# A change to a kernel

A Trainium2 kernel in raw Bass. Each change is traced through the code before it is run; then its result is given, and at the end why.

## The inputs

From the reference program:

~~~python
kernel_name = 'mk_seq_postln_d1_jaxref_r4_3487b8'
~~~

The reference program's inputs, by name, type and shape:

~~~text
L0_attn_x: float32 [8, 512, 256]
L0_attn_c_attn_w: float32 [768, 256]
L0_attn_c_attn_b: float32 [768]
L0_attn_q2l_w: float32 [32, 16]
L0_attn_q2l_b: float32 [32]
L0_attn_kv2l_w: float32 [32, 16]
L0_attn_kv2l_b: float32 [32]
L0_attn_l2o_w: float32 [16, 32]
L0_attn_l2o_b: float32 [16]
L0_attn_wqk_w: float32 [32, 32]
L0_attn_wqk_b: float32 [32]
L0_attn_cproj_w: float32 [256, 256]
L0_attn_cproj_b: float32 [256]
L0_ffn_norm_g: float32 [256]
L0_ffn_norm_b: float32 [256]
L0_ffn_slot_g: float32 [256]
L0_ffn_slot_b: float32 [256]
L0_ffn_scale: float32 [1]
L0_ffn_slot_embeds: float32 [16, 64, 256]
L0_ffn_Wg: float32 [16, 256, 512]
L0_ffn_bg: float32 [16, 512]
L0_ffn_Wu: float32 [16, 256, 512]
L0_ffn_bu: float32 [16, 512]
L0_ffn_Wd: float32 [16, 512, 256]
L0_ffn_bd: float32 [16, 256]
~~~

## The kernel

This version passes the check below. Parts that the changes do not touch are left out, as marked.

~~~python
import concourse.bass as bass
from concourse import mybir
B, T, C = 8, 512, 256
H, HD, L = 16, 16, 32
E, S, F, DO = 16, 64, 512, 256
P = 128
GH = P // L
G = H // GH
NT = T // P
NC = C // P
NS = E * S // P
NF = F // P
NP = E // 2
TERMS = 3
KS_ROWS = TERMS * L
EPS = 1e-5
SCALE = float(L) ** -0.5
MASKED = -1e30
RSQRT_MAGIC = 1597463007.0
NEWTON = 3
RING = 3
QUAD = 4
GROUP_SLOTS = 8
SPAN = G * GROUP_SLOTS
MAX_UNITS = ((0, 0, 4), (1, 0, 4), (2, 0, 2), (2, 2, 2), (3, 0, 2), (3, 2, 2))
EXP_UNITS = ((0, 0, 2), (0, 2, 2), (1, 0, 2), (1, 2, 2), (2, 0, 4), (3, 0, 4))
EXP_LAST = (1, 3, 4, 5)
STACK = tuple((n, h) for n in range(TERMS) for h in range(GH))
STACK_SHARES = (STACK[0::2], STACK[1::2])
SHARED_STACKS = 1
ROPE_TURNED = (("sin", 0, 0),)
EARLY_FILLERS = 8
FILLERS = {("lat", 0, 0): 4}
PV_WITH = (1, 1, 3, 3)
UNIT_SLOTS = GROUP_SLOTS / len(MAX_UNITS)
PE_AT = {"lat": -20.25, "wqk": -9.25, "max": 0.0, "neg": 11.0, "exp": 13.25, "v": 14.55, "pv": 15.75, "yT": 28.75, "yTT": 53.5, "cproj": 58.5, "wv": -10.384, "seT": 5.624}
ACT_AT = {"stack": -9.0, "xth": -30.5, "lat": -22.0, "khi": -12.85, "qhi": -9.58, "neg": 9.57, "exp": 11.74, "y": 22.25, "yTT": 52.85, "apply": 76.25, "wlat": -30.402, "senorm": -2.024, "seT": 7, "seh": 9.429}
DVE_AT = {"xtl": -32.0, "blat": -28.9, "kvrows": -28.8, "slotg": -28.781, "shuffle": -21.3, "cos": -17.25, "qlo": -10.0, "max": -3.11, "negmax": 6.05, "v": 11.5, "yT": 26.15, "cproj": 55.1, "ln": 56.75, "wlat": -30.314, "wv": -17.071, "sestat": -23.24, "sescale": -7.5, "sel": 9.985}
POOL_AT = {"sin": -26.06, "add": -23.69, "klo": -21.92, "mask": 2.69, "bias": 42.5}
SP_AT = {"xt": -52.5, "x": 28.5, "stack": -22.15, "store": 83.25}
PE_EARLY = {("lat", 0, 1): -11.099, ("lat", 0, 2): -6.473, ("lat", 0, 3): 2.93, ("wqk", 0, 0): -9.817, ("wqk", 0, 1): -5.784, ("wqk", 0, 2): 5.42, ("v", 0): 14.309}
ACT_EARLY = {("lat", 0, 1): -17.39, ("lat", 0, 2): -6.025, ("lat", 0, 3): 2.059, ("khi", 0, 0): -14.377, ("khi", 0, 1): -5.841, ("khi", 0, 2): 5.453, ("qhi", 0, 0): -13.3, ("qhi", 0, 1): -4.402, ("qhi", 0, 2): 4.692, ("xth", 1): 1.5, ("stack", 0, 0): -6.105}
DVE_EARLY = {("shuffle", 0, 0): -18.709, ("shuffle", 0, 1): -12.839, ("shuffle", 0, 2): -6.098, ("cos", 0, 0): -18.483, ("cos", 0, 1): -8.794, ("cos", 0, 2): 0.11, ("qlo", 0, 0): -11.852, ("qlo", 0, 1): -3.193, ("qlo", 0, 2): 3.507, ("xtl", 1): 0.126, ("v", 0): 11.369}
POOL_EARLY = {("sin", 0, 0): -27.356, ("sin", 0, 1): -14.142, ("sin", 0, 2): -12.276, ("add", 0, 0): -20.727, ("add", 0, 1): -14.137, ("add", 0, 2): -5.746, ("klo", 0, 0): -20.699, ("klo", 0, 1): -12.957, ("klo", 0, 2): -2.743}
SP_EARLY = {("stack", 0, 0): -23.836, ("stack", 0, 1): -10.032, ("stack", 0, 2): -1.655}
def order(at, front=(), last=(), join=(), early={}):
    todo = []
    def add(slot, step):
        todo.append((early.get(step, slot + at[step[0]]), len(todo), step))
    for b in range(B):
        for name in at:
# ... lines 52 to 66 left out
            elif name in ("seT", "seh", "sel"):
                for c in range(NC if b == 0 else 0):
                    add(0, (name, b, c))
            elif name not in ("wv", "wlat", "blat", "kvrows", "slotg", "senorm", "sestat", "sescale") or b == 0:
# ... lines 71 to 73 left out
    for w in range(-2, B):
        for name, ahead, *more in (last if w == B - 1 else front):
            b = ahead if name == "weight" else w + ahead
            if 0 <= b < B:
                left = join[n] if n < len(join) else 0
                while len(attention) > left:
                    steps.append(attention.pop(0))
# ... lines 81 to 97 left out
PE_FRONT = (
    ("sumT", -1, 1), ("topT", 0), ("c2", 0, 0), ("zT", 1), ("c2", 0, 1), ("topB", 0), ("sumB", -1, 1), ("slots", -1, 1), ("s1", 1, 0),
    ("c2", 0, 2), ("c2", 0, 3), ("s1", 1, 1), ("sumT", 0, 0), ("s1", 1, 2), ("s1", 1, 3), ("sumB", 0, 0), ("slots", 0, 0),
)
ACT_FRONT = (
    ("c2", 0, 0), ("c2", 0, 1), ("xn", 1), ("e", 0, 0), ("e", 0, 1), ("sumB", -1, 1), ("zh", 1), ("e", 0, 2), ("c2", 0, 2), ("s1", 1, 0),
    ("c2", 0, 3), ("e", 0, 3), ("s1", 1, 1), ("s1", 1, 2), ("s1", 1, 3), ("sumB", 0, 0),
)
DVE_FRONT = (
    ("sumT", -1, 1), ("topT", 0), ("zT", 1), ("sub", 0, 0), ("sub", 0, 1), ("xn", 1), ("sub", 0, 2), ("sub", 0, 3), ("slots", -1, 1),
    ("s1", 1, 0), ("s1", 1, 1), ("sumT", 0, 0), ("s1", 1, 2), ("s1", 1, 3), ("rows", 1), ("slots", 0, 0),
)
POOL_FRONT = (
    ("lo", 0, 0), ("lo", 0, 1), ("sum", 0, 0), ("lo", 0, 2), ("zl", 1), ("lo", 0, 3), ("sum", 0, 1),
)
SP_FRONT = (("c2", 0, 0), ("c2", 0, 1), ("slots", -1, 1), ("z", 2), ("slots", 0, 0), ("c2", 0, 2), ("c2", 0, 3))
PE_LAST = (
    ("topT", 0), ("c2", 0, 0), ("sumT", -1, 1), ("topB", 0), ("sumB", -1, 1), ("slots", -1, 1), ("c2", 0, 1), ("slots", 0, 0),
    ("sumT", 0, 0), ("slots", 0, 1), ("sumB", 0, 0), ("c2", 0, 2), ("sumT", 0, 1), ("c2", 0, 3), ("sumB", 0, 1),
)
ACT_LAST = (
    ("c2", 0, 0), ("e", 0, 0), ("e", 0, 1), ("sumB", -1, 1), ("e", 0, 2), ("c2", 0, 1), ("e", 0, 3), ("weight", 0, 1),
    ("weight", 0, 2), ("weight", 0, 3), ("early", 0), ("sumB", 0, 0), ("c2", 0, 2), ("late", 0), ("c2", 0, 3), ("sumB", 0, 1),
)
DVE_LAST = (
    ("topT", 0), ("sumT", -1, 1), ("sub", 0, 0), ("sub", 0, 1), ("sub", 0, 2), ("sub", 0, 3), ("slots", -1, 1), ("weight", 0, 1),
    ("sumT", 0, 0), ("weight", 0, 2), ("early", 0), ("slots", 0, 0), ("late", 0), ("sumT", 0, 1), ("slots", 0, 1),
)
POOL_LAST = (
    ("lo", 0, 0), ("lo", 0, 1), ("sum", 0, 0), ("lo", 0, 2), ("lo", 0, 3), ("sum", 0, 1),
)
SP_LAST = (("weight", 0, 1), ("weight", 0, 2), ("weight", 0, 3), ("early", 0, 0), ("slots", -1, 1), ("early", 0, 1), ("late", 0), ("slots", 0, 0),
           ("c2", 0, 0), ("c2", 0, 1), ("c2", 0, 2), ("c2", 0, 3), ("slots", 0, 1))
PE_JOIN = (20, 8, 4, 3, 1)
ACT_JOIN = (11, 7, 4, 2, 1, 1, 1, 1, 1, 1, 1, 1, 1, 1, 1, 1, 1, 1, 1, 1, 1, 1, 1, 1, 1, 1, 1, 1, 1, 1, 1, 1, 1, 1, 1, 1, 1)
DVE_JOIN = (5, 4, 4, 3, 2, 2)
SP_JOIN = (5, 4, 2, 2, 2, 2, 2, 2, 2, 2, 2, 1, 1, 1)
POOL_JOIN = ()
LAST_SLOTS = {("slots", B - 1, 0): 0, ("sumT", B - 1, 0): 1, ("slots", B - 1, 1): 2, ("sumB", B - 1, 0): 1, ("c2", B - 1, 2): 3, ("sumT", B - 1, 1): 1,
              ("c2", B - 1, 3): 3, ("sumB", B - 1, 1): 1}
PAIR_STEPS = ("lat", "max", "exp", "v", "yTT", "cproj", "wv", "seT", "zT", "s1", "topT", "topB", "sumT", "sumB", "c2", "slots")
MISC_STEPS = ("wqk", "neg", "yT")
def block_kernel(nc, a, out):
    f32, f32r, bf16, i32 = mybir.dt.float32, mybir.dt.float32r, mybir.dt.bfloat16, mybir.dt.int32
    ALU, ACT, AX = mybir.AluOpType, mybir.ActivationFunctionType, mybir.AxisListType
    pe_steps = order(PE_AT, PE_FRONT, PE_LAST, PE_JOIN, PE_EARLY)
    slot_of, turn_of, FILLS = fills(pe_steps)
    misc_no = {s: n for n, s in enumerate(s for s in pe_steps if s[0] in MISC_STEPS)}
    x1_dram = nc.dram_tensor("x1_dram", (B, P, NT * C), f32).ap()
    z_dram = nc.dram_tensor("z_dram", (B, P, NT * C), f32).ap()
    c2_dram = nc.dram_tensor("c2_dram", (B, P, NS * T), f32).ap()
    sl_dram = nc.dram_tensor("sl_dram", (E, P, NC, B, S), f32).ap()
    KB = 1024
    at = [(nc.sbuf_base + 63) // 64 * 64]
    def place(name, shape, dt, offset=None):
        size = 2 if dt == bf16 else 4
        for n in shape[1:]:
            size *= n
        size = (size + 31) // 32 * 32
        base = at[0] if offset is None else offset
        if offset is None:
            at[0] += size
        assert base + size <= nc.sbuf_usable_end, (name, base + size)
        return nc.alloc_sbuf_tensor_at(name, shape, dt, offset=base)
# ... lines 162 to 247 left out
    s1s, c1, dh, dl = [], [], [], []
    def rows_of(i):
        s1s.append(place(f"s1s{i}", [P, NT, E * S], f32))
        c1.append(place(f"c1{i}", [P, NT, E * S], f32))
    def dispatch_of(i):
        dh.append(place(f"dh{i}", [P, NT, 512], f32r))
        dl.append(place(f"dl{i}", [P, NT, 512], f32r))
# ... lines 255 to 257 left out
    e2 = [place(f"e2{i}", [P, 2, T], f32) for i in range(4)]
# ... lines 259 to 298 left out
    bdb = [place(f"bdb{i}", [P, DO], f32) for i in range(2)]
    c2 = [place(f"c2{i}", [P, NS, T], f32, raw_at[i]) for i in range(2)]
    y3 = [place(f"y3{i}", [P, NT, C], f32, hidden_at + i * 4 * KB) for i in range(2)]
    st3 = place("st3", [P, NT, 6], f32)
# ... lines 303 to 307 left out
    ring = [nc.alloc_psum_tensor(f"ring{r}", [P, 2, 512], f32) for r in range(RING)]
    tail = nc.alloc_psum_tensor("tail", [P, 2, 512], f32)
    misc, ybank = tail[:, 0, :], tail[:, 1, :]
    pairs = ring + [tail]
    sem = nc.alloc_semaphore
# ... lines 313 to 324 left out
    cosed, shuffled, sined, roped = sem("cosed"), sem("shuffled"), sem("sined"), sem("roped")
    q_high, k_high, k_low = sem("q_high"), sem("k_high"), sem("k_low")
    stacked = [sem(f"stacked{g}") for g in range(G)]
    max_placed = [sem(f"max_placed{g}") for g in range(G)]
    neg_ready = sem("neg_ready")
    masked = sem("masked")
    ln_ready, applied = sem("ln_ready"), sem("applied")
    x1_stored, z_stored = sem("x1_stored"), sem("z_stored")
    dve_chain = sem("dve_chain")
    z_loaded = [sem(f"z_loaded{i}") for i in range(2)]
    z_high, z_low, xn_high, xn_low = sem("z_high"), sem("z_low"), sem("xn_high"), sem("xn_low")
    s1_max, rows_ready = sem("s1_max"), sem("rows_ready")
    topped, shifted, e_made, d_low, summed = (sem(n) for n in ("topped", "shifted", "e_made", "d_low", "summed"))
    c2_stored, sl_stored = [sem(f"c2_stored{k}") for k in range(4)], [sem(f"sl_stored{h}") for h in range(2)]
    waited = sem("waited")
    w_loaded = [[sem(f"w_loaded{i}_{k}") for k in range(4)] for i in range(2)]
    bias_loaded = [sem(f"bias_loaded{i}") for i in range(2)]
    w_high, w_low, w_low_pool = sem("w_high"), sem("w_low"), sem("w_low_pool")
    early_high, early_loaded, wd_low = sem("early_high"), sem("early_loaded"), sem("wd_low")
    gated, hid_high, hid_low = sem("gated"), sem("hid_high"), sem("hid_low")
    down_filled, down_drained = sem("down_filled"), sem("down_drained")
    eo_placed = [sem(f"eo_placed{i}") for i in range(2)]
    c2_loaded = [[sem(f"c2_loaded{i}_{k}") for k in range(NS // 2)] for i in range(2)]
    x1_loaded = [sem(f"x1_loaded{i}") for i in range(2)]
    c2_used = sem("c2_used")
    acc_filled, acc_drained = [sem(f"acc_filled{i}") for i in range(2)], [sem(f"acc_drained{i}") for i in range(2)]
    scale_ready, out_ready = sem("scale_ready"), sem("out_ready")
    out_stored = [sem(f"out_stored{i}") for i in range(2)]
    def slot(step):
        return slot_of[step]
    def fill_count(step, done=1):
        return turn_of[step] + done
    def misc_count(step, done=1):
        return misc_no[step] + done
    def last_read(engine, g):
        read = ("exp", B - 1, g, len(EXP_UNITS) - 1)
        engine.wait_ge(pair_filled[slot(read)], fill_count(read))
    def stack_rows(engine, g, n, h):
        rows = slice(h * L, (h + 1) * L)
        parts = (slice(1, 3), slice(0, 4, 2), slice(1, 4, 2))[n]
        engine.dma_start(fp(qks[n * L:(n + 1) * L, g, :, h, :]), fp(stg[g % 2][rows, parts, :])).then_inc(stacked[g], 16)
    def group(b, g, done=1):
        return b * G + g + done
    def bcast(ap, shape):
        return ap.to_broadcast(shape)
    def heads_of(tile, heads, n):
        if heads == 2:
            return tile[:, :, 0:n]
        return tile[:, :, :].rearrange("p k s -> p (k s)")[:, 0:heads * n].rearrange("p (h n) -> p h n", n=n)
    FIRST_SPLITS = (1, 2, 3, 0)
    READY = (B - 1) * S
    GBD_DVE, LOW_DVE, BLAT_DVE, ROWS_DVE, STAT_DVE, WV_DVE = 1, 5, 9, 11, 15, 16
    SE_DVE = WV_DVE + 2 + 3 * NEWTON + 1
    MASK_READY, POOL_SETUP = 8, 10
    IN_LAT, IN_SMALL, IN_ROPE, IN_SG, IN_SE, IN_TAIL = 5, 7, 2, 3, 1, 4
    ATTN_CHAIN, COMBINE_CHAIN = G + G + 3 + 1 + 3 * NEWTON, 13
    CHAIN = B * ATTN_CHAIN + B * 2
    cos2, sin2 = (bcast(t[:, :].unsqueeze(1), [P, 2, T]) for t in (cos, sin))
    GU_FIRST = (slot(("slots", B - 1, 1)) + 1) % RING
    GU_FILLS = [len(range((r - GU_FIRST) % RING, 2 * NF, RING)) for r in range(RING)]
    gu_filled = [sem(f"gu_filled{r}") for r in range(RING)]
    gu_drained = [sem(f"gu_drained{r}") for r in range(RING)]
    def gu_slot(i, f):
        return (i * NF + f + GU_FIRST) % RING
    def gu_count(p, i, f, done=1):
        r = gu_slot(i, f)
        return p * GU_FILLS[r] + (i * NF + f) // RING + done
    acc = ((ring[gu_slot(1, 1)], tail), (ring[gu_slot(1, 2)], ring[gu_slot(1, 3)]))
    last_down = ring[gu_slot(1, 2)]
    EARLY = 3
    HALVES = (range(0, NT // 2), range(NT // 2, NT))
    def mm3(dst, lh, ll, rh, rl, first, last):
        nc.tensor.matmul(dst, lh, rh, start=first, stop=False)
        nc.tensor.matmul(dst, ll, rh, start=False, stop=False)
        return nc.tensor.matmul(dst, lh, rl, start=False, stop=last)
    def fp(ap):
        return ap.bitcast(f32)
    def first(p):
        return isinstance(p, int) and p == 0
    def apart(engine):
        engine.sem_inc(waited, 1)
    def repeat(engine, round_, n):
        round_(0)
        with engine.Fori(1, n) as i:
            round_(i)
    with nc.Block() as block:
        @block.sync
        def _(sp):
            def x_t(b):
                sp.dma_start(xt[b % 2][:, :, :], a["x_t"][b, :, :].rearrange("(c p) t -> p c t", p=P)).then_inc(xt_loaded[b % 2], 16)
# ... lines 415 to 423 left out
            sp.dma_start(l2b[:, :], a["l2o_bias"]).then_inc(in_small, 16)
            sp.dma_start(se[:, :, :], a["slots"].rearrange("(n p) d -> p n d", p=P)).then_inc(in_se, 16)
            x_t(1)
            sp.dma_start(cw[:, :, :], a["cproj_t"].rearrange("(c p) n -> p c n", p=P)).then_inc(in_tail, 16)
# ... lines 428 to 430 left out
            def load_z(b):
                sp.wait_ge(z_stored, (b + 1) * 16)
                sp.dma_start(z[b % 2][:, :, :], z_dram[b, :, :]).then_inc(z_loaded[b % 2], 16)
            def load_weight(p, i, k):
                e = 2 * p + i
                dst, src = (
                    (sl[i], sl_dram[e, :, :, :, :].rearrange("p c b s -> p c (b s)")),
                    (wg[i], a["wg"][e, :, :].rearrange("(c p) f -> p c f", p=P)),
                    (wu[i], a["wu"][e, :, :].rearrange("(c p) f -> p c f", p=P)),
                    (wd[i], a["wd"][e, :, :].rearrange("(c p) f -> p c f", p=P)),
                )[k]
                sp.dma_start(dst[:, :, :], src).then_inc(w_loaded[i][k], 16)
            def load_bias(p, i):
                e = 2 * p + i
                sp.dma_start(bias_e[i][:, :], a["bias_e"][e, :, :]).then_inc(bias_loaded[i], 16)
                sp.dma_start(bdb[i][:, :], bcast(a["bd"][e, :, :], [P, DO])).then_inc(bias_loaded[i], 16)
            for st in order(SP_AT, SP_FRONT, SP_LAST, SP_JOIN, SP_EARLY):
# ... lines 448 to 457 left out
                elif name == "stack":
# ... lines 459 to 461 left out
                    if b:
                        done = ("exp", b - 1, g, len(EXP_UNITS) - 1)
                        sp.wait_ge(pair_filled[slot(done)], fill_count(done))
                    for n, h in STACK_SHARES[0] if group(b, g, 0) < SHARED_STACKS else STACK:
                        stack_rows(sp, g, n, h)
                elif name == "store":
# ... lines 468 to 470 left out
                elif name == "z":
                    if b < 2:
                        for read in (("lat", B - 1, G - 1), ("v", B - 1)):
                            sp.wait_ge(pair_filled[slot(read)], fill_count(read))
                        load_z(b)
                    else:
                        sp.wait_ge(pair_filled[slot(("zT", b - 2))], fill_count(("zT", b - 2)))
                        sp.wait_ge(z_low, b - 1)
                        load_z(b)
                    if b == B - 1:
                        sp.wait_ge(x1_stored, B * 16)
                        for k in range(1, 4):
                            load_weight(0, 1, k)
                        for i in range(2):
                            load_bias(0, i)
                elif name == "c2":
                    n = st[2]
                    sp.wait_ge(pair_drained[slot(st)], fill_count(st))
                    sp.dma_start(c2_dram[b, :, 2 * n * T:2 * (n + 1) * T], c2s[n][:, :, :]).then_inc(c2_stored[n], 16)
                elif name == "early":
                    sp.wait_ge(sl_stored[0], (B - 1) * NC * 16)
                    e = st[2]
                    if e == 1:
                        sp.wait_ge(summed, 4 * b + 1)
                    sp.dma_start(sl[e][:, :, 0:READY], sl_dram[e, :, :, 0:B - 1, :].rearrange("p c b s -> p c (b s)")).then_inc((w_loaded[0][0], early_loaded)[e], 16)
                elif name == "late":
                    done = ("slots", B - 1, 0)
                    sp.wait_ge(pair_drained[slot(done)], fill_count(done))
                    sp.dma_start(sl[1][:, :, READY:], sls[0][:, :, S:2 * S]).then_inc(w_loaded[1][0], 16)
                elif name == "weight":
                    if st == ("weight", 0, 1):
                        read = ("s1", B - 1, NT - 1)
                        sp.wait_ge(pair_filled[slot(read)], fill_count(read))
                    load_weight(0, b, st[2])
                elif name == "slots":
                    h = st[2]
                    sp.wait_ge(pair_drained[slot(st)], fill_count(st))
                    for d in range(NC):
                        dst = sl_dram[h * (E // 2):(h + 1) * (E // 2), :, d, b, :].rearrange("e p s -> p e s")
                        sp.dma_start(dst, sls[h][:, d, :].rearrange("p (e s) -> p e s", s=S)).then_inc(sl_stored[h], 16)
            def reload(p, i):
                n = 2 * p + i
                for count, k in ((1, 0), (2, 1)):
                    sp.wait_ge(w_low, 3 if first(p) and i == 0 else 3 * n + count)
                    apart(sp)
                    load_weight(p + 1, i, k)
# ... lines 517 to 525 left out
            def place_eo(p, i):
                sp.wait_ge(down_drained, 2 * p + i + 1)
                apart(sp)
                for r in range(2):
                    sp.dma_start(eo[i * S:(i + 1) * S, p, r::2, :], est[i][r * S:(r + 1) * S, :, :]).then_inc(eo_placed[i], 16)
# ... lines 531 to 533 left out
            def pair(p):
                reload(p, 0)
                if not first(p):
                    place_eo(p - 1, 1)
                    load_bias(p, 1)
                reload(p, 1)
                place_eo(p, 0)
                load_bias(p + 1, 0)
            repeat(sp, pair, NP - 1)
            def load_c2(q, i, k):
                b = 2 * q + i
                sp.dma_start(c2[i][:, 2 * k:2 * k + 2, :], c2_dram[b, :, 2 * k * T:2 * (k + 1) * T].rearrange("p (n t) -> p n t", n=2)).then_inc(c2_loaded[i][k], 16)
            def load_x1(q, i):
                sp.dma_start(x1b[i][:, :, :], x1_dram[2 * q + i, :, :]).then_inc(x1_loaded[i], 16)
            def store(q, i, tiles=range(NT), part=0):
                b = 2 * q + i
                ts = slice(tiles[0], tiles[-1] + 1)
                sp.wait_ge(out_ready, b + part + 1)
                apart(sp)
                sp.dma_start(out[b, :, :].rearrange("(n p) c -> p n c", p=P)[:, ts, :], y3[i][:, ts, :]).then_inc(out_stored[i], 16)
            place_eo(NP - 2, 1)
            load_bias(NP - 1, 1)
            for i in range(2):
                if i == 0:
                    sp.wait_ge(w_low, 3 * (E - 1))
                    sp.wait_ge(w_low_pool, E - 2)
                else:
                    sp.wait_ge(gu_filled[gu_slot(0, NF - 1)], gu_count(NP - 1, 0, NF - 1))
                for k in range(NS // 2):
# ... lines 563 to 586 left out
        def _(pool):
# ... lines 588 to 591 left out
            nc.gpsimd.memset(zeros[:, :, :], 0.0).then_inc(pool_ready, 1)
            pool.wait_ge(pool_ready, 5)
            for m in (ident, identb):
                nc.gpsimd.affine_select(out=m[:, :], in_=m[:, :], compare_op=ALU.not_equal, fill=1.0, base=0,
                                        pattern=[[-1, P]], channel_multiplier=1).then_inc(pool_ready, 1)
            nc.gpsimd.affine_select(out=maskb[:, :, :], in_=maskb[:, :, :], compare_op=ALU.is_ge, fill=MASKED, base=0,
                                    pattern=[[0, GH], [-1, P]], channel_multiplier=1).then_inc(pool_ready, 1)
            pool.wait_ge(pool_ready, MASK_READY)
            nc.gpsimd.memset(va[:, :, :, HD:L], 1.0).then_inc(pool_ready, 1)
            pool.wait_ge(pool_ready, 9)
            nc.gpsimd.memset(fp(qks[KS_ROWS:KS_ROWS + 2, :, 1, :, :]), 1.0).then_inc(pool_ready, 1)
            pool.wait_ge(pool_ready, POOL_SETUP)
            pool.wait_ge(setup_dve, GBD_DVE)
            g3 = gbd[:, :].rearrange("p (h o) -> p h o", o=HD)
            nc.gpsimd.affine_select(out=g3, in_=g3, compare_op=ALU.is_ge, fill=0.0, base=0,
                                    pattern=[[-HD, P // HD], [0, HD]], channel_multiplier=1).then_inc(gbd_masked, 1)
            pool.wait_ge(gbd_masked, 1)
            nc.gpsimd.affine_select(out=g3, in_=g3, compare_op=ALU.is_ge, fill=0.0, base=HD - 1,
                                    pattern=[[HD, P // HD], [0, HD]], channel_multiplier=-1).then_inc(gbd_masked, 1)
            pool.wait_ge(in_rope, IN_ROPE * 16)
            for st in order(POOL_AT, POOL_FRONT, POOL_LAST, POOL_JOIN, POOL_EARLY):
                name, b = st[:2]
                if name == "sin":
                    g = st[2]
                    if st in ROPE_TURNED:
                        src = ("lat", b, g)
                        pool.wait_ge(pair_drained[slot(src)], fill_count(src))
                        nc.gpsimd.tensor_tensor(out=rope[:, :, :], in0=lat[:, :, :], in1=cos2, op=ALU.mult).then_inc(cosed, 1)
                    else:
                        pool.wait_ge(shuffled, group(b, g))
                        nc.gpsimd.tensor_tensor(out=rot[:, :, :], in0=rot[:, :, :], in1=sin2, op=ALU.mult).then_inc(sined, 1)
                elif name == "add":
                    g = st[2]
                    if ("sin", b, g) not in ROPE_TURNED:
                        pool.wait_ge(sined, group(b, g))
                        pool.wait_ge(cosed, group(b, g))
                        nc.gpsimd.tensor_tensor(out=rope[:, :, :], in0=rope[:, :, :], in1=rot[:, :, :], op=ALU.add).then_inc(roped, 1)
                elif name == "klo":
                    g = st[2]
                    pool.wait_ge(k_high, group(b, g))
                    nc.gpsimd.tensor_tensor(out=stg[g % 2][:, 3, :], in0=rope[:, 1, :], in1=fp(stg[g % 2][:, 2, :]),
                                            op=ALU.subtract).then_inc(k_low, 1)
                elif name == "mask":
                    g, j = st[2:]
                    for u, unit in enumerate(EXP_UNITS):
                        if unit[0] == j:
                            done = ("exp", b, g, u)
                            pool.wait_ge(pair_drained[slot(done)], fill_count(done))
                    m = pt[j][:, :, 0:P]
                    nc.gpsimd.affine_select(out=m, in_=m, compare_op=ALU.is_ge, fill=0.0, base=0,
                                            pattern=[[0, GH], [1, P]], channel_multiplier=-1).then_inc(masked, 1)
                elif name == "bias":
                    if b == 0:
                        pool.wait_ge(in_tail, IN_TAIL * 16)
                    pool.wait_ge(x_loaded[b % 2], (b // 2 + 1) * 16)
                    nc.gpsimd.tensor_tensor(out=x[b % 2][:, :, :], in0=x[b % 2][:, :, :],
                                            in1=bcast(cpb[:, :].unsqueeze(1), [P, NT, C]), op=ALU.add).then_inc(x_biased, 1)
                elif name == "lo":
                    u = st[2]
                    h, rows = u // 2, slice(u % 2 * 2, u % 2 * 2 + 2)
                    pool.wait_ge(e_made, 4 * b + u + 1)
                    if b == 0 and u == 0:
                        last_read(pool, 2)
                    elif b == 0 and u == 2:
                        pool.wait_ge(y_filled, B * G)
                    nc.gpsimd.tensor_tensor(out=dl[h][:, rows, :], in0=e2[u][:, :, :], in1=fp(dh[h][:, rows, :]), op=ALU.subtract).then_inc(d_low, 1)
                elif name == "sum":
                    h = st[2]
                    n = 4 * b + 2 * h + 2
                    pool.wait_ge(e_made, n)
                    nc.gpsimd.tensor_tensor(out=e2[2 * h][:, :, :], in0=e2[2 * h][:, :, :], in1=e2[2 * h + 1][:, :, :], op=ALU.add).then_inc(summed, 1)
                    pool.wait_ge(summed, n - 1)
                    nc.gpsimd.tensor_tensor(out=e2[2 * h][:, 0, :], in0=e2[2 * h][:, 0, :], in1=e2[2 * h][:, 1, :], op=ALU.add).then_inc(summed, 1)
                elif name == "zl":
                    pool.wait_ge(z_high, b + 1)
                    nc.gpsimd.tensor_tensor(out=zl[b % 2][:, :, :], in0=z[b % 2][:, :, :], in1=fp(zh[b % 2][:, :, :]),
                                            op=ALU.subtract).then_inc(z_low, 1)
            def split_low(p, i):
                n = 2 * p + i
                pool.wait_ge(w_high, n * 4 + 3)
                nc.gpsimd.tensor_tensor(out=wul[i][:, :, :], in0=wu[i][:, :, :], in1=fp(wuh[i][:, :, :]), op=ALU.subtract).then_inc(w_low_pool, 1)
            def expert(p, i, more):
                if more:
                    split_low(p + i, 1 - i)
                for f in range(NF):
                    n = (2 * p + i) * NF + f
                    pool.wait_ge(hid_high, n + 1)
                    nc.gpsimd.tensor_tensor(out=hl[:, f, :], in0=hid[f % 2][:, :], in1=fp(hh[:, f, :]), op=ALU.subtract).then_inc(hid_low, 1)
            pool.wait_ge(w_high, FIRST_SPLITS.index(3) + 1)
            nc.gpsimd.tensor_tensor(out=wdl[0][:, :, :], in0=wd[0][:, :, :], in1=fp(wdh[0][:, :, :]), op=ALU.subtract).then_inc(wd_low, 1)
            def pair(p):
                for i in range(2):
                    expert(p, i, True)
            repeat(pool, pair, NP - 1)
            expert(NP - 1, 0, True)
            expert(NP - 1, 1, False)
        @block.scalar
        def _(act):
# ... lines 690 to 698 left out
            def split_high(p, i, k):
                act.wait_ge(w_loaded[i][k], (p + 1) * 16)
                if first(p) and i == 1 and k == 0:
                    act.wait_ge(early_loaded, 16)
                if k == 0:
                    for c in range(NC):
                        last = nc.scalar.activation(slh[i][:, c, :], sl[i][:, c, :], ACT.Identity, bias=nb_[:, c:c + 1])
                else:
                    last = nc.scalar.activation(highs[i][k][:, :, :], raw[i][k][:, :, :], ACT.Copy)
                last.then_inc(w_high, 1)
            for st in order(ACT_AT, ACT_FRONT, ACT_LAST, ACT_JOIN, ACT_EARLY):
# ... lines 710 to 766 left out
                elif name == "neg":
# ... lines 768 to 774 left out
                    act.wait_ge(misc_drained, misc_count(st))
                    act.dma_start(fp(qks[KS_ROWS:KS_ROWS + 2, g, 0, :, :]), fp(mts[g % 2][:, :])).then_inc(max_placed[g], 16)
                elif name == "exp":
                    j, h, heads = EXP_UNITS[st[3]]
# ... lines 779 to 836 left out
                elif name == "e":
# ... lines 838 to 850 left out
                    nc.scalar.activation(dh[h][:, rows, :], e2[u][:, :, :], ACT.Exp)
                    nc.scalar.activation(e2[u][:, :, :], e2[u][:, :, :], ACT.Exp).then_inc(e_made, 1)
                elif name == "sumB":
                    h = st[2]
# ... lines 855 to 886 left out
            def gelu(p, i, f):
                act.wait_ge(gu_filled[gu_slot(i, f)], gu_count(p, i, f))
                if f == 0:
                    act.wait_ge(bias_loaded[i], (p + 1) * 32)
                nc.scalar.activation(gate[f % 2][:, :], ring[gu_slot(i, f)][:, 0, :], ACT.Gelu, bias=bias_e[i][:, f:f + 1]).then_inc(gated, 1)
            def hid_split(p, i, f):
                if f == 0 and not (first(p) and i == 0):
                    act.wait_ge(down_filled, 2 * p + i)
                act.wait_ge(gu_drained[gu_slot(i, f)], gu_count(p, i, f))
                nc.scalar.activation(hh[:, f, :], hid[f % 2][:, :], ACT.Copy).then_inc(hid_high, 1)
# ... lines 897 to 915 left out
            def pair(p):
                for i in range(2):
                    expert(p, i, True)
# ... lines 919 to 921 left out
            def scale(q, i, tiles=range(NT), part=0):
                b = 2 * q + i
                act.wait_ge(scale_ready, b + part + 1)
                for k in tiles:
                    last = nc.scalar.activation(y3[i][:, k, :], y3[i][:, k, :], ACT.Identity, bias=nmr3[i][:, k:k + 1], scale=r3_[i][:, k:k + 1])
                last.then_inc(out_ready, 1)
            def combine_two(q):
                scale(q, 0)
                scale(q, 1)
# ... lines 931 to 935 left out
        def _(dve):
            count = [0]
            def link(ins):
                count[0] += 1
                ins.then_inc(setup_dve, 1)
                dve.wait_ge(setup_dve, count[0])
            def rsqrt(link, var, v, y, t):
                link(nc.vector.tensor_scalar(out=v, in0=var, scalar1=EPS, scalar2=None, op0=ALU.add))
                rsqrt_of(link, v, y, t)
            def rsqrt_of(link, v, y, t):
                link(nc.vector.tensor_scalar(out=y.bitcast(i32), in0=v.bitcast(i32), scalar1=-0.5, scalar2=RSQRT_MAGIC, op0=ALU.mult, op1=ALU.add))
                for _ in range(NEWTON):
                    link(nc.vector.scalar_tensor_tensor(out=t, in0=y, scalar=-0.5, in1=y, op0=ALU.mult, op1=ALU.mult))
                    link(nc.vector.tensor_tensor(out=t, in0=t, in1=v, op=ALU.mult))
                    link(nc.vector.scalar_tensor_tensor(out=y, in0=t, scalar=1.5, in1=y, op0=ALU.add, op1=ALU.mult))
# ... lines 951 to 954 left out
            def blink(ins):
                chain[0] += 1
                ins.then_inc(dve_chain, 1)
                dve.wait_ge(dve_chain, chain[0])
# ... lines 959 to 961 left out
            def split_low(p, i, k):
                dve.wait_ge(w_high, (2 * p + i) * 4 + (FIRST_SPLITS.index(k) if first(p) and i == 0 else k) + 1)
                if k == 0:
                    for c in range(NC):
                        last = nc.vector.scalar_tensor_tensor(out=sll[i][:, c, :], in0=sl[i][:, c, :], scalar=nb_[:, c:c + 1],
                                                              in1=fp(slh[i][:, c, :]), op0=ALU.add, op1=ALU.subtract)
                else:
                    last = nc.vector.tensor_tensor(out=lows[i][k][:, :, :], in0=raw[i][k][:, :, :], in1=fp(highs[i][k][:, :, :]), op=ALU.subtract)
                last.then_inc(w_low, 1)
            for st in order(DVE_AT, DVE_FRONT, DVE_LAST, DVE_JOIN, DVE_EARLY):
# ... lines 972 to 975 left out
                if name == "xtl":
                    dve.wait_ge(x_high, b + 1)
                    nc.vector.tensor_tensor(out=xtl[b % 2][:, :, :], in0=xt[b % 2][:, :, :], in1=fp(xth[b % 2][:, :, :]), op=ALU.subtract).then_inc(x_low, 1)
                elif name == "v":
                    dve.wait_ge(full, fill_count(st))
# ... lines 981 to 1012 left out
                elif name == "wv":
# ... lines 1014 to 1016 left out
                    nc.vector.tensor_copy(bv[:, :], tile[:, 0, C:2 * C])
                    nc.vector.tensor_tensor(out=wvl[:, :, :], in0=tile[:, :, 0:C], in1=fp(wvh[:, :, :]), op=ALU.subtract).then_inc(empty, 1)
                elif name == "sestat":
                    dve.wait_ge(in_se, IN_SE * 16)
# ... lines 1021 to 1031 left out
                elif name == "sel":
                    c = st[2]
                    dve.wait_ge(se_high, c + 1)
                    nc.vector.tensor_tensor(out=sel_[:, c, :], in0=seT[:, c, :], in1=fp(seh[:, c, :]), op=ALU.subtract).then_inc(se_ready, 1)
                elif name == "shuffle":
                    g = st[2]
# ... lines 1038 to 1057 left out
                elif name == "qlo":
                    g = st[2]
                    dve.wait_ge(q_high, group(b, g))
                    nc.vector.scalar_tensor_tensor(out=stg[g % 2][:, 0, :], in0=misc[:, :], scalar=bwq[:, 0:1],
                                                   in1=fp(stg[g % 2][:, 1, :]), op0=ALU.add, op1=ALU.subtract).then_inc(misc_drained, 1)
                elif name == "max":
                    g = st[2]
# ... lines 1065 to 1068 left out
                elif name == "negmax":
# ... lines 1070 to 1076 left out
                    nc.vector.scalar_tensor_tensor(out=negmax[:, g, 1, :, :].bitcast(f32r), in0=mx[:, g, :, :], scalar=-1.0,
                                                   in1=negmax[:, g, 0, :, :], op0=ALU.mult, op1=ALU.subtract).then_inc(neg_ready, 1)
                elif name == "yT":
                    g = st[2]
# ... lines 1081 to 1118 left out
                elif name == "xn":
                    dve.wait_ge(xn_high, b + 1)
                    nc.vector.tensor_tensor(out=xnl[:, :, :], in0=xn[:, :, :], in1=fp(xnh[:, :, :]), op=ALU.subtract).then_inc(xn_low, 1)
                elif name == "s1":
                    n = st[2]
                    dve.wait_ge(full, fill_count(st))
                    last = nc.vector.tensor_reduce(out=m1[:, b % 2, n:n + 1], in_=tile[:, :, :], axis=AX.XY, op=ALU.max, negate=True)
                    if n == 0:
                        last.then_inc(s1_max, 1)
                    else:
                        most = xn[:, :, :].rearrange("p c t -> p (c t)")
                        if n == 1:
                            src = ("s1", b, 0)
                            dve.wait_ge(pair_drained[slot(src)], fill_count(src))
                        else:
                            dve.wait_ge(topped, 3 * b + n - 1)
                        nc.vector.tensor_tensor(out=most, in0=s1s[b % 2][:, 0, :] if n == 1 else most, in1=tile[:, :, :].rearrange("p k s -> p (k s)"),
                                                op=ALU.max).then_inc(topped, 1)
                elif name == "rows":
                    for t in range(NT):
                        done = ("s1", b, t)
                        dve.wait_ge(pair_drained[slot(done)], fill_count(done))
                    nc.vector.reciprocal(rowsum_r[:, b, :], cs[:, b % 2, :]).then_inc(rows_ready, 1)
                elif name == "topT":
                    dve.wait_ge(full, fill_count(st))
                    nc.vector.tensor_reduce(out=m2[:, :], in_=tile[:, :, :].rearrange("p k (j q) -> p (k j) q", q=P), axis=AX.X, op=ALU.max,
                                            negate=True).then_inc(empty, 1)
                elif name == "sub":
                    u = st[2]
                    h, rows = u // 2, slice(u % 2 * 2, u % 2 * 2 + 2)
                    src = ("topB", b)
                    if u == 0:
# ... lines 1151 to 1153 left out
                    elif u % 2 == 0:
                        read = ("sumT", b - 1, h)
                        dve.wait_ge(pair_filled[slot(read)], fill_count(read))
                    nc.vector.tensor_tensor(out=e2[u][:, :, :], in0=s1s[b % 2][:, rows, h * 512:(h + 1) * 512],
                                            in1=bcast(pairs[slot(src)][:, h, :].unsqueeze(1), [P, 2, 512]),
                                            op=ALU.add).then_inc(shifted if u < 3 else pair_drained[slot(src)], 1)
                elif name == "sumT":
                    n = slice(st[2] * 4, st[2] * 4 + 4)
                    dve.wait_ge(full, fill_count(st))
                    blink(nc.vector.tensor_reduce(out=es[:, n], in_=tile[:, 0, :].rearrange("p (j q) -> p j q", q=P), axis=AX.X, op=ALU.add))
                    nc.vector.reciprocal(res[:, n], es[:, n]).then_inc(empty, 1)
                elif name == "slots":
                    h = st[2]
                    dve.wait_ge(full, fill_count(st))
                    dve.wait_ge(sl_stored[h], b * NC * 16)
                    if b == 0:
                        read = ("cproj", B - 1)
                        dve.wait_ge(pair_filled[slot(read)], fill_count(read))
                    dve.wait_ge(pair_drained[slot(("sumB", b, h))], fill_count(("sumB", b, h)))
                    for d in range(NC):
                        last = nc.vector.scalar_tensor_tensor(out=sls[h][:, d, :], in0=tile[:, d, :], scalar=ng[:, d:d + 1], in1=sls[h][:, 1, :],
                                                              op0=ALU.mult, op1=ALU.mult)
                    last.then_inc(empty, 1)
                elif name == "early":
                    dve.wait_ge(early_high, 1)
                    for c in range(NC):
                        nc.vector.scalar_tensor_tensor(out=sll[0][:, c, 0:READY], in0=sl[0][:, c, 0:READY], scalar=nb_[:, c:c + 1],
                                                       in1=fp(slh[0][:, c, 0:READY]), op0=ALU.add, op1=ALU.subtract)
                elif name == "late":
                    dve.wait_ge(w_high, len(FIRST_SPLITS))
                    for c in range(NC):
                        last = nc.vector.scalar_tensor_tensor(out=sll[0][:, c, READY:], in0=sls[0][:, c, 0:S], scalar=nb_[:, c:c + 1],
                                                              in1=fp(slh[0][:, c, READY:]), op0=ALU.add, op1=ALU.subtract)
                    last.then_inc(w_low, 1)
                elif name == "weight":
                    split_low(0, b, st[2])
            assert chain[0] == CHAIN, chain[0]
            def hidden(p, i, f):
                n = (2 * p + i) * NF
                dve.wait_ge(gated, n + f + 1)
                dve.wait_ge(hid_low, n + max(f - 1, 0))
                nc.vector.scalar_tensor_tensor(out=hid[f % 2][:, :], in0=ring[gu_slot(i, f)][:, 1, :], scalar=bias_e[i][:, NF + f:NF + f + 1],
                                               in1=gate[f % 2][:, :], op0=ALU.add, op1=ALU.mult).then_inc(gu_drained[gu_slot(i, f)], 1)
            def drain_down(p, i, tile=tail):
                dve.wait_ge(down_filled, 2 * p + i + 1)
                dve.wait_ge(eo_placed[i], p * 32)
                for m in range(2):
                    last = nc.vector.tensor_tensor(out=est[i][:, 2 * m:2 * m + 2, :], in0=tile[:, m, :].rearrange("p (q o) -> p q o", q=2),
                                                   in1=bcast(bdb[i][:, :].unsqueeze(1), [P, 2, DO]), op=ALU.add)
                last.then_inc(down_drained, 1)
# ... lines 1204 to 1218 left out
            def pair(p):
                for i in range(2):
                    expert(p, i, True)
# ... lines 1222 to 1225 left out
            def norm_out(q, i, tiles=range(NT), part=0):
                b = 2 * q + i
                ts = slice(tiles[0], tiles[-1] + 1)
                chain = [0]
                def clink(ins):
                    chain[0] += 1
                    ins.then_inc(dve_chain, 1)
                    dve.wait_ge(dve_chain, CHAIN + (b + part) * COMBINE_CHAIN + chain[0])
                    apart(dve)
# ... lines 1235 to 1254 left out
            def combine_two(q):
                norm_out(q, 0)
                norm_out(q, 1)
# ... lines 1258 to 1262 left out
        def _(pe):
            def fill(bank, n):
                for _ in range(n):
                    nc.tensor.matmul(bank, identb[:, :], maskb[:, :, :], start=True, stop=True)
# ... lines 1267 to 1283 left out
            for st in pe_steps:
# ... lines 1285 to 1408 left out
                elif name == "s1":
                    t = st[2]
                    if t == 0:
                        pe.wait_ge(xn_low, b + 1)
                        if b == 0:
                            pe.wait_ge(se_ready, NC)
                    rows = slice(t * P, (t + 1) * P)
                    for k in range(2):
                        cols = slice(k * 512, (k + 1) * 512)
                        for c in range(NC):
                            last = mm3(tile[:, k, :], xnh[:, c, rows], xnl[:, c, rows], seh[:, c, cols], sel_[:, c, cols], c == 0, c == NC - 1)
                    last.then_inc(full, 1)
                elif name == "topT":
                    pe.wait_ge(topped, 3 * b + 3)
                    most = xn[:, :, :].rearrange("p c t -> p (c t)")
# ... lines 1424 to 1426 left out
                elif name == "topB":
                    src = ("topT", b)
                    pe.wait_ge(pair_drained[slot(src)], fill_count(src))
                    for n in range(NS):
                        last = nc.tensor.transpose(tile[:, n // 4, n % 4 * P:(n % 4 + 1) * P], bcast(m2[:, n:n + 1], [P, P]), ident[:, :])
                    last.then_inc(full, 1)
                elif name == "sumT":
                    h = st[2]
                    pe.wait_ge(summed, 4 * b + 2 * h + 2)
                    for j in range(4):
                        last = nc.tensor.transpose(tile[:, 0, j * P:(j + 1) * P], e2[2 * h][:, 0, j * P:(j + 1) * P], ident[:, :])
                    last.then_inc(full, 1)
                elif name == "sumB":
                    h = st[2]
                    src = ("sumT", b, h)
                    pe.wait_ge(pair_drained[slot(src)], fill_count(src))
                    for j in range(4):
                        last = nc.tensor.transpose(tile[:, 0, j * P:(j + 1) * P], bcast(res[:, 4 * h + j:4 * h + j + 1], [P, P]), ident[:, :])
                    last.then_inc(full, 1)
                elif name == "c2":
                    n = st[2]
                    if n == 0:
                        for t in range(NT):
                            src = ("s1", b, t)
                            pe.wait_ge(pair_drained[slot(src)], fill_count(src))
                    for k in range(2):
                        for t in range(NT):
                            last = nc.tensor.transpose(tile[:, k, t * P:(t + 1) * P], c1[b % 2][:, t, (2 * n + k) * P:(2 * n + k + 1) * P], ident[:, :])
                    last.then_inc(full, 1)
                elif name == "slots":
                    h = st[2]
                    if h == 0:
                        pe.wait_ge(z_low, b + 1)
                    for d in range(NC):
                        for t in range(NT):
                            if d == 0 and t % 2 == 0:
                                pe.wait_ge(d_low, 4 * b + 2 * h + t // 2 + 1)
                            last = mm3(tile[:, d, :], zh[b % 2][:, t, d * P:(d + 1) * P], zl[b % 2][:, t, d * P:(d + 1) * P], dh[h][:, t, :], dl[h][:, t, :],
                                       t == 0, t == NT - 1)
                    last.then_inc(full, 1)
            def gate_up(p, i, f):
                r = gu_slot(i, f)
                pe.wait_ge(gu_drained[r], gu_count(p, i, f, 0))
                if first(p) and i * NF + f < RING:
                    pe.wait_ge(pair_drained[r], FILLS[r])
                if f == 0:
                    pe.wait_ge(w_low, 3 if first(p) and i == 0 else (2 * p + i) * 3 + 2)
                    if not (first(p) and i == 0):
                        pe.wait_ge(w_low_pool, 2 * p + i)
                cols = slice(f * P, (f + 1) * P)
                for k, (wh, wlo) in enumerate(((wgh[i], wgl[i]), (wuh[i], wul[i]))):
                    for c in range(NC):
                        last = mm3(ring[r][:, k, :], wh[:, c, cols], wlo[:, c, cols], slh[i][:, c, :], sll[i][:, c, :], c == 0, c == NC - 1)
                last.then_inc(gu_filled[r], 1)
            def down_step(p, i, tile=tail):
# ... lines 1482 to 1488 left out
                for m in range(B // 2):
                    rows = slice(m * P, (m + 1) * P)
                    for f in range(NF):
                        last = mm3(tile[:, m // 2, m % 2 * DO:(m % 2 + 1) * DO], hh[:, f, rows], hl[:, f, rows], wdh[i][:, f, :], wdl[i][:, f, :],
                                   f == 0, f == NF - 1)
                last.then_inc(down_filled, 1)
            def pair(p):
                for i in range(2):
                    gate_up(p, i, 0)
                    gate_up(p, i, 1)
                    if i == 1:
                        down_step(p, 0)
                    elif not first(p):
                        down_step(p - 1, 1)
                    gate_up(p, i, 2)
                    gate_up(p, i, 3)
            repeat(pe, pair, NP)
            def combine(q, i, blocks=range(NS), tiles=range(NT)):
                b = 2 * q + i
                for n in blocks:
# ... lines 1509 to 1513 left out
                    for t in tiles:
                        last = nc.tensor.matmul(acc[i][t // 2][:, t % 2, 0:DO], c2[i][:, n, t * P:(t + 1) * P], eo[:, n, b, :],
                                                start=(n == 0), stop=(n == NS - 1))
                    if n == NS - 1:
# ... lines 1518 to 1531 left out
            def combine_two(q):
                for i in range(2):
                    pe.wait_ge(acc_drained[i], q)
                    apart(pe)
                    combine(q, i)
# ... lines 1537 to 1544 left out
def kernel(**inputs):
# ... lines 1546 to 1548 left out
    def blocks(v):
        return np.ascontiguousarray(v.reshape(-1, P).T)
# ... lines 1551 to 1560 left out
    arrays = {
        "x": n["x"], "x_t": n["x"].transpose(0, 2, 1), "c_attn_w": n["c_attn_w"],
        "b_qk": blocks(n["c_attn_b"][0:2 * C]), "b_v": blocks(n["c_attn_b"][2 * C:3 * C]),
        "cos_t": np.tile(np.cos(angle), (GH, 1)), "sin_t": np.tile(np.sin(angle) * sign, (GH, 1)),
        "wl": wl, "wq": wq, "b_lat": np.stack([np.tile(n["q2l_b"], GH), np.tile(n["kv2l_b"], GH)], axis=1), "b_wq": np.tile(n["wqk_b"], GH)[:, None],
        "kv_rows": np.tile(n["kv2l_w"], (1, P // HD)), "kv2l_b": n["kv2l_b"],
        "l2o_rows": np.tile(n["l2o_w"].T, (1, P // HD)), "l2o_bias": np.tile(n["l2o_b"], P // HD)[None, :],
# ... lines 1568 to 1574 left out
    aps = {k: nc.dram_tensor(f"in_{k}", v.shape, mybir.dt.from_np(v.dtype), kind="ExternalInput").ap() for k, v in arrays.items()}
    out = nc.dram_tensor("out", (B, T, C), mybir.dt.float32, kind="ExternalOutput").ap()
# ... lines 1577 to 1580 left out
~~~

## The check

Each version is built for the chip and then run in the instruction-level simulator with its race detector on. The run must end, and the outputs must be finite and agree with the reference within bounds. A version can fail by a data race, a semaphore race, a deadlock, NaN or inf, wrong values, a read of memory that it has not written, or a refusal by the build. The simulator fills memory that was never written with NaN and refuses most reads of bytes that still belong to an earlier tile. The race detector takes semaphore waits and drains, with what follows from them, as order. Queue order serves between TensorE's matmuls and transposes, except in the row-tile case below; on another engine it does not order a compute instruction's write after an earlier compute instruction's read, whatever the distance. It also counts as data races, when nothing orders them, two engines on one PSUM bank and 32-partition quadrant, reads included; two matmuls from different row tiles of one tiling mode into one bank and quadrant; and two Pool instructions in which different Q7 cores both read or both write the same 16 partitions, the cores being counted from each operand's start partition. A wait on an engine's compute instruction covers its earlier compute instructions. Most reads of SBUF or PSUM bytes last written under another tensor's name are refused, padding included.

## Change 1, to the kernel above

~~~diff
--- before.py
+++ after.py
@@ -113,18 +113,19 @@
 SP_FRONT = (("c2", 0, 0), ("c2", 0, 1), ("slots", -1, 1), ("z", 2), ("slots", 0, 0), ("c2", 0, 2), ("c2", 0, 3))
 PE_LAST = (
     ("topT", 0), ("c2", 0, 0), ("sumT", -1, 1), ("topB", 0), ("sumB", -1, 1), ("slots", -1, 1), ("c2", 0, 1), ("slots", 0, 0),
-    ("sumT", 0, 0), ("slots", 0, 1), ("sumB", 0, 0), ("c2", 0, 2), ("sumT", 0, 1), ("c2", 0, 3), ("sumB", 0, 1),
+    ("sumT", 0, 0), ("slots", 0, 1), ("sumB", 0, 0), ("sumT", 0, 1), ("c2", 0, 2), ("c2", 0, 3), ("sumB", 0, 1),
 )
 ACT_LAST = (
     ("c2", 0, 0), ("e", 0, 0), ("e", 0, 1), ("sumB", -1, 1), ("e", 0, 2), ("c2", 0, 1), ("e", 0, 3), ("weight", 0, 1),
     ("weight", 0, 2), ("weight", 0, 3), ("early", 0), ("sumB", 0, 0), ("c2", 0, 2), ("late", 0), ("c2", 0, 3), ("sumB", 0, 1),
 )
 DVE_LAST = (
-    ("topT", 0), ("sumT", -1, 1), ("sub", 0, 0), ("sub", 0, 1), ("sub", 0, 2), ("sub", 0, 3), ("slots", -1, 1), ("weight", 0, 1),
-    ("sumT", 0, 0), ("weight", 0, 2), ("early", 0), ("slots", 0, 0), ("late", 0), ("sumT", 0, 1), ("slots", 0, 1),
+    ("topT", 0), ("sumT", -1, 1), ("sub", 0, 0), ("sub", 0, 1), ("sub", 0, 2), ("sub", 0, 3), ("lo", 0, 0), ("slots", -1, 1), ("lo", 0, 1),
+    ("lo", 0, 2), ("lo", 0, 3), ("sumT", 0, 0), ("weight", 0, 1), ("weight", 0, 2), ("early", 0), ("sumT", 0, 1), ("slots", 0, 0), ("late", 0),
+    ("slots", 0, 1),
 )
 POOL_LAST = (
-    ("lo", 0, 0), ("lo", 0, 1), ("sum", 0, 0), ("lo", 0, 2), ("lo", 0, 3), ("sum", 0, 1),
+    ("sum", 0, 0), ("sum", 0, 1),
 )
 SP_LAST = (("weight", 0, 1), ("weight", 0, 2), ("weight", 0, 3), ("early", 0, 0), ("slots", -1, 1), ("early", 0, 1), ("late", 0), ("slots", 0, 0),
            ("c2", 0, 0), ("c2", 0, 1), ("c2", 0, 2), ("c2", 0, 3), ("slots", 0, 1))
@@ -340,6 +341,7 @@
     w_loaded = [[sem(f"w_loaded{i}_{k}") for k in range(4)] for i in range(2)]
     bias_loaded = [sem(f"bias_loaded{i}") for i in range(2)]
     w_high, w_low, w_low_pool = sem("w_high"), sem("w_low"), sem("w_low_pool")
+    d_low_last = sem("d_low_last")
     early_high, early_loaded, wd_low = sem("early_high"), sem("early_loaded"), sem("wd_low")
     gated, hid_high, hid_low = sem("gated"), sem("hid_high"), sem("hid_low")
     down_filled, down_drained = sem("down_filled"), sem("down_drained")
@@ -659,6 +661,8 @@
                     h = st[2]
                     n = 4 * b + 2 * h + 2
                     pool.wait_ge(e_made, n)
+                    if b == B - 1:
+                        pool.wait_ge(d_low_last, 2 * h + 1)
                     nc.gpsimd.tensor_tensor(out=e2[2 * h][:, :, :], in0=e2[2 * h][:, :, :], in1=e2[2 * h + 1][:, :, :], op=ALU.add).then_inc(summed, 1)
                     pool.wait_ge(summed, n - 1)
                     nc.gpsimd.tensor_tensor(out=e2[2 * h][:, 0, :], in0=e2[2 * h][:, 0, :], in1=e2[2 * h][:, 1, :], op=ALU.add).then_inc(summed, 1)
@@ -1174,6 +1178,11 @@
                         last = nc.vector.scalar_tensor_tensor(out=sls[h][:, d, :], in0=tile[:, d, :], scalar=ng[:, d:d + 1], in1=sls[h][:, 1, :],
                                                               op0=ALU.mult, op1=ALU.mult)
                     last.then_inc(empty, 1)
+                elif name == "lo":
+                    u = st[2]
+                    h, rows = u // 2, slice(u % 2 * 2, u % 2 * 2 + 2)
+                    dve.wait_ge(e_made, 4 * b + u + 1)
+                    nc.vector.tensor_tensor(out=dl[h][:, rows, :], in0=e2[u][:, :, :], in1=fp(dh[h][:, rows, :]), op=ALU.subtract).then_inc(d_low_last, 1)
                 elif name == "early":
                     dve.wait_ge(early_high, 1)
                     for c in range(NC):
@@ -1460,7 +1469,10 @@
                     for d in range(NC):
                         for t in range(NT):
                             if d == 0 and t % 2 == 0:
-                                pe.wait_ge(d_low, 4 * b + 2 * h + t // 2 + 1)
+                                if b < B - 1:
+                                    pe.wait_ge(d_low, 4 * b + 2 * h + t // 2 + 1)
+                                else:
+                                    pe.wait_ge(d_low_last, 2 * h + t // 2 + 1)
                             last = mm3(tile[:, d, :], zh[b % 2][:, t, d * P:(d + 1) * P], zl[b % 2][:, t, d * P:(d + 1) * P], dh[h][:, t, :], dl[h][:, t, :],
                                        t == 0, t == NT - 1)
                     last.then_inc(full, 1)
~~~

### Trace

1. The hunks in order.
- PE_LAST: sumT(7,1) moves ahead of c2(7,2).
- DVE_LAST: four lo steps are added around slots(6,1), and sumT(7,1) moves ahead of slots(7,0).
- POOL_LAST: the lo steps are gone, leaving two sum steps.
- A new semaphore, d_low_last, is allocated.
- Pool sum, b = 7: waits d_low_last >= 2h+1; touches e2[2h] and e2[2h+1].
- DVE lo: writes dl[h], reads e2[u] and dh[h], increments d_low_last.
- PE slots: for b = 7, waits d_low_last in place of d_low.

2. PE order. The tail is now slots(7,0) in slot 0, sumT(7,0) in 1, slots(7,1) in 2, sumB(7,0) in 1, sumT(7,1) in 1, c2(7,2) in 3, c2(7,3) in 3, sumB(7,1) in 1. Does the turn order within a pair change? Slot 1 still sees sumT0, sumB0, sumT1, sumB1, and slot 3 still sees c2 2, c2 3. The keys in `LAST_SLOTS` name steps, so the assignment holds; `fills` is partly left out. PE sumT(7,1) needs sumB(7,0) drained by ACT, and ACT_LAST has sumB(7,0) before c2(7,2). No reversal appears here.

3. Can DVE block by taking sumT(7,1) before slots(7,0)? PE reaches sumT(7,1) after slots(7,0), sumT(7,0), slots(7,1), sumB(7,0). slots(7,0) sits in pair 0, which none of the next ones uses, so its missing drain holds nothing. sumB(7,0) needs `pair_drained` of sumT(7,0), and DVE does that before weight 1. ACT sumB(7,0) follows its weight and early steps, which need loads from SP. ACT late comes after c2(7,2) and feeds only c2(7,3) and sumB(7,1) behind it. DVE late needs `w_high` from ACT late, which can wait only on slots(7,0), drained just ahead of it. The circle does not close on the printed lines.

4. Can the DVE lo steps block? lo(0) waits e_made >= 29, lo(1) 30, lo(2) 31, lo(3) 32. All four subs are issued before. ACT e(0) and e(1) come before ACT sumB(6,1). ACT e(2) would have to follow PE slots(6,1), because dh[1] is still read there; its wait lines are left out. PE reaches slots(6,1) after sumB(6,1), which needs DVE sumT(6,1), early in DVE_LAST. DVE drains slots(6,1) before lo(1), so PE c2(7,1) and ACT c2(7,1), which precede e(3), are not held by lo(2) or lo(3). No deadlock is seen.

5. Counts of d_low_last. There is one writer, DVE, with values 1, 2, 3, 4 for u = 0..3. PE slots(7,0) waits 1 at t = 0 and 2 at t = 2; slots(7,1) waits 3 and 4. Tile t = 0, 1 of dl[h] are written by u = 2h (rows 0:2), t = 2, 3 by u = 2h+1 (rows 2:4). The values match. The old d_low is used for b = 0..6 and ends at 28; the last wait for it is 4*6+2+1+1 = 28. Closed.

6. Is dl[h] written while PE still reads it for b = 6? `nc.scalar.activation(dh[h][:, rows, :] ...)` overwrites dh[h], read by the same matmuls, ahead of e_made. That guard is in left-out lines, but lo waits e_made behind it. The Pool writes of b = 6 precede those matmuls through d_low, so the change of writer is ordered by the same chain. Operands are SBUF only, two inputs starting at partition 0, legal on VectorE.

7. Pool sum(7,0) writes e2[0] in place. DVE lo(0) reads e2[0]; the wait d_low_last >= 1 covers it. For h = 1, >= 3 covers lo(2), the reader of e2[2]. The sum only reads e2[1] and e2[3], and two readers on different engines in SBUF do not conflict. Within this buffer and these engines, waiting for 2h+1 is enough.

8. Who reuses e2[1] after the sum, though? SP's early step has
`if e == 1: sp.wait_ge(summed, 4 * b + 1)`
and then a DMA into `sl[e][:, :, 0:READY]`. For b = 7 the value is 29. The summed counts are 4 per batch, so 28 closes batch 6 and 29 is exactly the first add of sum(7,0), the one that reads e2[1]. e2[0] is written again by increment 30 and read by sumT, so 29 cannot free e2[0]. What can 29 free? sl[1] holds NC * 512 fp32 = 4 KiB per partition; e2[1] is `[P, 2, T]` fp32, also 4 KiB. The placement of sl is in the left-out lines, but a wait on exactly that increment is meaningful only for bytes that the first Pool add finishes with, and e2[1] fits in size and time.

9. Did 29 cover the lo read before? The old Pool order was lo(0), lo(1), sum(0): the wait on the Pool add's completion covered the earlier Pool lo(1), reader of e2[1]. Now lo(1) runs on DVE. The chain to the DMA is: SP waits summed 29; Pool waited e_made 30 and d_low_last 1; d_low_last 1 is DVE lo(0). DVE lo(1) makes the value 2, which nobody on this path awaits.

10. Does another SP wait cover DVE lo(1)? SP_LAST runs weight 1, 2, 3, early 0, slots(6,1), early 1. The slots step waits `pair_drained` of slots(6,1), incremented by DVE. DVE_LAST places that drain between lo(0) and lo(1), so it precedes the read. early 0 waits sl_stored[0] of batch 6. The weight loads wait for s1(7,3) filled. None comes from DVE lo(1) or later. PE slots(7,0) does wait for 2, but SP consults that only at late and slots(7,0), after the early DMA.

11. By example: e_made reaches 30 while DVE is in the drain of slots(6,1). Pool adds, summed becomes 29, and SP issues the load of sl[1]. DVE lo(1) then reads e2[1] with nothing ordering it against the DMA write. With h = 1, lo(3) reads e2[3] outside d_low_last 3 in the same manner; whether anything reuses e2[3] on summed 31 is not printed.

12. Weighing. The order, counts and dl hand-over close. The open place is lo(7,1) on DVE against the early DMA into sl[1]: the missing order is certain on every schedule, and the one inferred piece is that sl[1] lies over e2[1]. The forecast is a data race on those bytes, met before any wrong value is judged.

Verdict before the run: it fails with a data race (chance of passing: 13 in 100).

### Result

The version failed with a data race.

~~~text
RaceCondition: Single-core race (core 0)
WRITE(sl1_182) without proper synchronization with prior op READ(e21_145) which is DVE instruction #849, but this WRITE is only synchronized with DVE instructions through #848. The current op is SDMA packets on HWDGE queue of SP (qSPDynamicHW) engines 0,1,2,3,4,5,6,7,8,9,10,11,12,13,14,15 (#498 on engine 0).
Prior Instruction I-5837 : DVE TensorTensor wait:S[e_made]>=30 out=[dt.float32r@dl0_149_set+1024:[[2048, 128], [1, 1024]]] in=[dt.float32@e21_145_set:[[1024, 128], [1, 1024]], dt.float32@dh0_148_set+1024:[[2048, 128], [1, 1024]]] op=AluOpType.subtract  update:S[d_low_last]++1
Current Instruction I-909 :  SP DMACopy wait:S[summed]>=29 out=[dt.float32@sl1_182_set:[[1024, 128], [512, 2], [1, 448]]] in=[dt.float32@sl_dram_set+131072:[[512, 256], [1, 1], [1, 448]]] queue=qSPDynamicHW mode=Copy oob_is_err=True cce_op=AluOpType.bypass single_packet=False ant_dge_precooked=False  update:S[early_loaded]+=16
~~~

## Trying a fix

Step 9 found it: `summed >= 29` releases the DMA write of `sl1` after `d_low_last` 1, DVE #848, while #849 is lo(7,1), which reads `e21` and makes `d_low_last` 2. The Pool add must wait for both readers of its pair, 2h+2, which restores `summed`'s old meaning.

~~~diff
--- before.py
+++ after.py
@@ -663,5 +663,5 @@
                     pool.wait_ge(e_made, n)
                     if b == B - 1:
-                        pool.wait_ge(d_low_last, 2 * h + 1)
+                        pool.wait_ge(d_low_last, 2 * h + 2)
                     nc.gpsimd.tensor_tensor(out=e2[2 * h][:, :, :], in0=e2[2 * h][:, :, :], in1=e2[2 * h + 1][:, :, :], op=ALU.add).then_inc(summed, 1)
                     pool.wait_ge(summed, n - 1)
~~~

Count 29 of `summed` now follows lo(7,1), and 31 follows lo(7,3), so both adds again imply both reads. The counts 2 and 4 are reached. lo(7,1) needs only e(7,1) and the drain of slots(6,1), and PE slots(6,1) precedes every consumer of sum(7,0), so no circle is visible. The remaining risk is a race or deadlock in a left-out wait, perhaps from the moved steps, hidden so far by this race. Chance of passing: 84 in 100.

The patched version passed the check.

The pass confirms the cure for these inputs, not on a chip. Two readings need correction: #848 is not `d_low_last` 1, since `("slots", -1, 1)` stands between lo(7,0) and lo(7,1) and ends in its drain; and "must wait" is too strong, as SP could wait instead. Pool's first add gives up its overlap with that drain and lo(7,1). The count 4 for h = 1 was not tested alone.

## Why change 1 failed

The deciding rule comes from the check: between engines only semaphore waits and drains, with what follows from them, give order, and a wait on an engine's compute instruction covers its earlier compute instructions, not later ones. In the passing kernel Pool ran lo(7,0), lo(7,1), sum(7,0), so the add's completion covered both reads. A chip is exposed too: the Trainium skill's architecture page says engines synchronize only through semaphores and that unsynced access to the same memory is a real hazard. A late lo(7,1) would read slot data and spoil `dl[0]`.

The trace in hindsight. The forecast was right, by the real cause. Step 9 decided it, and step 10 shut the other SP waits. One side remark in step 3 is false: ACT late "feeds only c2(7,3) and sumB(7,1) behind it". DVE late waits `dve.wait_ge(w_high, len(FIRST_SPLITS))`, a count of 4, so it is fed as well; the same step uses that link a sentence later.

The other numbers recount: 29, 28, 4 KiB for each buffer, and d_low_last 1 to 4. Steps 8 and 12 inferred that `sl[1]` lies over e2[1], which the message confirms. Steps 2, 3, 4 and 6 leaned on left-out lines. Step 11's doubt about e2[3] has no report against it; the patched version has Pool wait for 4 there, so lo(7,3) is covered whether or not anything reuses those bytes.

To carry over. When a read moves from one engine to another, find every later writer of the bytes that relied on the old engine's completion count, including a DMA into another tensor laid over them, and check that some wait, on the moved read or on a later instruction of its new engine, now orders it before that write.
